# A change to a kernel

A Trainium2 kernel in raw Bass. Each change is traced through the code before it is run; then its result is given, and at the end why.

## The inputs

From the reference program:

~~~python
kernel_name = 'mk_vit_tower_d1_tok_img256_r4_ecae91'
~~~

The reference program's inputs, by name, type and shape:

~~~text
x: float32 [32, 64, 64, 1]
L0_tok_p_w: float32 [3, 32]
L0_tok_p_b: float32 [32]
L0_tok_fw1: float32 [4, 32, 32, 12, 12, 2]
L0_tok_fw2: float32 [4, 32, 32, 12, 12, 2]
L0_tok_w_w: float32 [4, 32, 32]
L0_tok_w_b: float32 [4, 32]
L0_tok_bn_g: float32 [4, 32]
L0_tok_bn_b: float32 [4, 32]
L0_tok_q_w: float32 [32, 1]
L0_tok_q_b: float32 [1]
L0_attn_W_qkv: float32 [192, 64]
L0_attn_b_qkv: float32 [192]
L0_attn_kln_w: float32 [16, 1, 4]
L0_attn_kln_b: float32 [16, 1, 4]
L0_attn_vln_w: float32 [16, 1, 4]
L0_attn_vln_b: float32 [16, 1, 4]
L0_attn_W_proj: float32 [64, 64]
L0_attn_b_proj: float32 [64]
L0_ffn_Wr: float32 [64, 64]
L0_ffn_br: float32 [64]
L0_ffn_W1: float32 [64, 64, 128]
L0_ffn_b1: float32 [64, 128]
L0_ffn_W2: float32 [64, 128, 64]
L0_ffn_b2: float32 [64, 64]
~~~

## The kernel

This version passes the check below. Parts that the changes do not touch are left out, as marked.

~~~python
import concourse.bass as bass
from concourse import mybir
from contextlib import ExitStack
import numpy as np
B, S, CH, LAYERS = 32, 64, 32, 4
QG, JN = 4, 8
KX, KY = 24, 12
KG = KX // QG
GM = KG * KY * 2
NPIX = S * S
CW = 512
NC = NPIX // CW
YF = KY * 2
XB = 4
EPS = 1e-5
# ... lines 16 to 21 stand in the diff
    y, ky = np.arange(S, dtype=f), np.arange(KY, dtype=f)
    kx = np.array(list(range(12)) + list(range(52, 64)), dtype=f)
    cy, sy = np.cos(two_pi * np.outer(y, ky)), np.sin(two_pi * np.outer(y, ky))
# ... lines 25 to 28 left out
    fyw = np.zeros((QG, 32, 2, 2, 16), f)
# ... lines 30 to 33 left out
    txs = np.zeros((QG, 32, 2, 2, S), f)
# ... lines 35 to 37 left out
    tyx = np.zeros((2, 2, 2, 4, QG, 2, S), f)
# ... lines 39 to 65 left out
    out = dict(tri=tri, pid=pid, fxs=fxs.reshape(128, 128), fyw=fyw.reshape(128, 64), txs=txs.reshape(128, 256), tyx=tyx.reshape(128, 128),
               ident=np.eye(128), avg=avg, grid=grid, mask=mask, iota=iota,
               f1=f1.reshape(128, 96), f2=f2.reshape(128, 24), gs=gs.reshape(12, GM), tyl=tyl.reshape(128, 128), txl=txl.reshape(128, 256))
    return {k: np.ascontiguousarray(v.astype(np.float32)) for k, v in out.items()}
def vit_tower(nc, x, lift_w, fw, w_w, scales, q_w, q_b, W_qkv, b_qkv, kln_w, kln_b, vln_w, vln_b,
# ... lines 71 to 77 left out
    with ctx:
        def sb(name, shape, dt=fp32):
            return ctx.enter_context(nc.sbuf_tensor(name, shape, dt))
        def sem(name):
            return ctx.enter_context(nc.semaphore(name))
        big = sb("big", [128, JN, NPIX])
        pool_ = sb("pool", [128, 18432])
        modes, work = pool_[:, 0:9216], pool_[:, 9216:18432]
        spec = pool_[:, 3072:9216].rearrange("p (k x b) -> p k x b", k=6, x=32)
        wslot = [pool_[:, n:n + 1536] for n in (0, 1536, 9216, 10752)]
        vt = pool_[:, 9216:15360].rearrange("p (s n) -> p s n", s=3)
        dx = pool_[:, 15360:17408].rearrange("p (q c f) -> p q c f", q=QG, c=16)
        ysp = pool_[:, 12288:18432].rearrange("p (k r c b) -> p k r c b", k=3, r=2, c=CH)
        zt = pool_[:, 3072:11264].rearrange("p (s x n) -> p s x n", s=2, x=32)
        stats = pool_[:, 11264:11648].rearrange("p (n s) -> p n s", s=6)
        pix = pool_[:, 0:2048].rearrange("p (s n) -> p s n", s=2)
# ... lines 94 to 101 left out
        wlate = [pool_[:, n:n + 1536] for n in (9216, 10752, 12288, 13824)]
        wlast = [pool_[:, 0:1536], pool_[:, 1536:3072]] + wlate
        vlow = [pool_[:, n:n + 1024] for n in (15360, 16384, 1536, 10752, 12288, 13824)]
# ... lines 105 to 110 stand in the diff
        flat = big[:, :, :].rearrange("p j n -> p (j n)")
        pos = [0]
        def tail(n, rows=128):
            pos[0] += n
            return flat[0:rows, pos[0] - n:pos[0]]
        TT = 16
# ... lines 117 to 123 left out
        mx, ixf, gate = tail(128), tail(128), tail(64)
        acc = tail(1024)
        first, second, chosen = tail(1024), tail(1024), tail(512).bitcast(bf16)
        before = tail(17 * 64)
        pos_ = xc[:, 0:1024]
        ntile, base = tail(64), tail(64)
# ... lines 130 to 136 stand in the diff
        ysel = [gl, lg]
        assert pos[0] <= JN * NPIX
        wpos = [0]
        def tailw(n, rows):
            wpos[0] += n
            return modes[0:rows, wpos[0] - n:wpos[0]]
# ... lines 143 to 145 left out
        w2_all = [pool_[:, 9216 + n * 64:9280 + n * 64] for n in range(EXPERTS)]
        w1_all = [pool_[:, 13312 + n * 128:13440 + n * 128] for n in range(EXPERTS // 2)]
        w2_all += [modes[:, 1024 + n * 65:1088 + n * 65] for n in range(SLOT_TILES - EXPERTS)]
        w1_all += [modes[:, 3104 + n * 128:3232 + n * 128] for n in range((SLOT_TILES - EXPERTS) // 2)]
        w12 = modes[:, 1024:3104].rearrange("p (n c) -> p n c", c=65)
        b1_first = modes[:, 5152:5216]
        b1_all = [b1_first[:, n:n + 1] for n in range(EXPERTS)] + [w12[:, n, 64:65] for n in range(SLOT_TILES - EXPERTS)]
        qscaled = sb("qscaled", [128, 32])
        shift = pool_[:, 12032:12160]
# ... lines 155 to 158 left out
        slot = sb("slot", [128, 32], mybir.dt.uint32)
# ... lines 160 to 162 left out
        ident, avg = sb("ident", [128, 128]), sb("avg", [128, 128])
        liftt = sb("liftt", [128, 32])
        params = sb("params", [128, LAYERS, PCOLS])
        cur = sb("cur", [128, PCOLS])
        spare = params[:, 0:3, :].rearrange("p l n -> p (l n)")
# ... lines 168 to 174 stand in the diff
        qcol = sb("qcol", [128, 32])
        qb2 = sb("qb", [128, 2])
        qb, qbias = qb2[:, 0:1], qb2[:, 1:2]
        banks = ctx.enter_context(nc.psum_tensor("banks", [128, 4096], fp32))
        pairs = [banks[:, n * 1024:(n + 1) * 1024] for n in range(4)]
        PA, PB, PC, PD = [[p[:, 0:512], p[:, 512:1024]] for p in pairs]
# ... lines 181 to 194 left out
        marks_set = sem("marks_set")
        wl_in = [sem(f"wl_in{n}") for n in range(4)]
        g_done, gs_ready, t1_full, t1_taken, ex_full = (sem("g_done"), sem("gs_ready"), sem("t1_full"), sem("t1_taken"),
# ... lines 198 to 204 stand in the diff
        stat_done = sem("stat_done")
        bn_chain, bn_mm, bn_sq, bn_done = sem("bn_chain"), sem("bn_mm"), sem("bn_sq"), sem("bn_done")
        pool_past, dve_past, pe_past = sem("pool_past"), sem("dve_past"), sem("pe_past")
        out_sent, q_prep = sem("out_sent"), sem("q_prep")
# ... lines 209 to 211 left out
        var_ready, std_ready, sq_ready = sem("var_ready"), sem("std_ready"), sem("sq_ready")
        kv_full, q_full, qt_ready, kv_taken, kv_ready = (sem("kv_full"), sem("q_full"), sem("qt_ready"),
                                                         sem("kv_taken"), sem("kv_ready"))
        kvm_full, kvm_ready, att_full, rt_ready = sem("kvm_full"), sem("kvm_ready"), sem("att_full"), sem("rt_ready")
        proj_full, gelu_ready, lg_full = sem("proj_full"), sem("gelu_ready"), sem("lg_full")
        dif_ready, exp_ready, comb_ready = sem("dif_ready"), sem("exp_ready"), sem("comb_ready")
        ct_full, ct_ready, bias_full = sem("ct_full"), sem("ct_ready"), sem("bias_full")
# ... lines 219 to 231 stand in the diff
        CL = CI + CF
        M_XY, M_Z = 1024, 0
        STEPS = 6
        GROUPS = SLOT_TILES // 4
        NFIRST = 16 * (4 + QG)
        NCONST = 16 * (5 * QG + 5 + 1)
        XJ = 16 * QG
        block = ctx.enter_context(nc.Block())
        @block.sync
        def _(sp):
# ... lines 242 to 250 left out
            sp.dma_start(ident[:, :], c_ident).then_inc(first_in, 16)
# ... lines 252 to 287 left out
            for dst, src in ((fxs, c_fxs), (fyw, c_fyw), (txs, c_txs), (tyx, c_tyx), (avg, c_avg)):
                sp.dma_start(dst[:, :], src).then_inc(consts_in, 16)
# ... lines 290 to 317 left out
            sp.dma_start(wlt, w_last).then_inc(low_in, 16)
            sp.dma_start(tyl, c_tyl).then_inc(low_in, 16)
            sp.wait_ge(v_full, 5)
            sp.dma_start(txl, c_txl).then_inc(low_in, 16)
            sp.wait_ge(bn_done, LAYERS)
            for dst, src in ((wqkv[0:64, :], W_qkv), (wqkv[64:65, :], b_qkv.rearrange("(a n) -> a n", a=1)),
# ... lines 324 to 326 left out
                sp.dma_start(dst, src).then_inc(tail_in, 16)
            for n, src in enumerate((kln_w, vln_w, kln_b, vln_b)):
                sp.dma_start(lnwb[:, n * 64:(n + 1) * 64],
                             src.rearrange("h (a o) d -> a (h o d)", a=1).broadcast_to([128, 64])).then_inc(tail_in, 16)
            pv = pixels_out.rearrange("(q j) (h r n) -> r q j h n", q=QG, h=2, r=4)
            for j in range(JN):
                sp.wait_ge(b_free, B0 + LAYERS * BL - BF + j * 2 + 4)
                for r in range(4):
                    sp.dma_start(pv[r][:, j], proj[r * 32:r * 32 + QG, j, :, :]).then_inc(pixels_sent[j // 4], 16)
            for h in range(2):
                sp.wait_ge(pixels_sent[h], 256)
                for q in range(QG):
                    sp.dma_start(res[q * 32:(q + 1) * 32, h * 512:(h + 1) * 512].rearrange("p (j n) -> p j n", j=4),
                                 pixels_out[q * JN + h * 4:q * JN + h * 4 + 4].rearrange("j (xp n) -> xp j n", xp=32)).then_inc(res_in, 16)
            sp.wait_ge(low_full, 1)
            for n in range(4):
                sp.dma_start(pool_[:, 9216 + n * 2048:11264 + n * 2048], w_first[:, n * 2048:(n + 1) * 2048]).then_inc(first_sent, 16)
# ... lines 344 to 368 stand in the diff
            marks += [(g * 32, g * 32 + 32, 14, 1.0 - 2.0 * (g % 2)) for g in range(QG)]
            for n, (r0, r1, c, value) in enumerate(marks):
# ... lines 371 to 378 left out
            nz = SLOT_TILES * 64 // 2
            pool.memset(big[:, 0, 0:nz], 0.0).then_inc(zeroed, 1)
            pool.wait_ge(zeroed, 5)
            for h in range(2):
                pool.dma_start(slots_x[h * SLOT_TILES * 64:(h + 1) * SLOT_TILES * 64, :].rearrange("(p r) n -> p (r n)", p=128),
# ... lines 384 to 387 left out
            for n, (dst, value) in enumerate(fills):
# ... lines 389 to 392 left out
            for k in range(2):
                pool.wait_ge(slot_ready, k + 1)
# ... lines 395 to 411 stand in the diff
            act.wait_ge(consts_in, NCONST)
            def forward(l):
# ... lines 414 to 421 left out
            def inverse(l):
                def u_out(p, c, a):
                    full, free, P = ((c_full, c_free, PC), (d_full, d_free, PD))[a]
# ... lines 425 to 453 left out
            def mixed_out(k):
                y = vlow[k].rearrange("p (b n) -> p b n", n=32)
                for v in range(2):
                    o = (k % 3) * 1024 + v * 512
                    act.wait_ge(v_taken, 2 * k + v + 1)
                    act.activation(y[:, :, v * 12:v * 12 + 12], banks[:, o:o + 384].rearrange("p (x b) -> p b x", b=B),
                                   ACT.Copy).then_inc(v_copied, 1)
# ... lines 461 to 480 left out
            def xt_out(n):
                for b in range(4):
                    act.wait_ge(xt_full, n * 4 + b + 1)
                    act.activation(xt[0:64, b * 512:(b + 1) * 512], (PB + PC)[b][0:64, :], ACT.Copy).then_inc(xt_ready, 1)
            deviation(1, 1.0, TT)
            xt_out(0)
            for b in range(4):
                act.wait_ge(kv_taken, b + 1)
                act.activation(sq[:, b * 512:(b + 1) * 512], xc[:, b * 512:(b + 1) * 512], ACT.Square).then_inc(sq_ready, 1)
            for b in range(4):
                act.wait_ge(q_full, b + 1)
                act.activation(qt[:, b * 512:(b + 1) * 512], (PC + PD)[b][0:64, :], ACT.Copy).then_inc(qt_ready, 1)
            deviation(2, 1.0 / 3, 512)
            act.preload_act_table(ACT.Gelu)
            for b in range(2):
                act.wait_ge(proj_full, b + 1)
                act.activation(gl[:, b * 512:(b + 1) * 512], PA[b][:, :], ACT.Gelu).then_inc(gelu_ready, 1)
# ... lines 498 to 501 left out
            act.activation(gate[:, 16:32], gate[:, 0:16], ACT.Exp).then_inc(exp_ready, 1)
            def turned(g):
                act.wait_ge(xg_turned, g + 1)
                if g > 1:
                    act.wait_ge(hid_full, g - 1)
                act.activation(xgt[:, g % 2, :], PA[g % 2][:, 0:256], ACT.Copy).then_inc(xgt_ready, 1)
# ... lines 508 to 519 left out
            for g in range(GROUPS):
                if g + 2 < GROUPS:
                    turned(g + 2)
                if g + 1 < GROUPS:
                    if (g + 1) * 4 >= EXPERTS:
                        act.wait_ge(wd_in[g + 1 - EXPERTS // 4], 128)
                    units(g + 1)
        @block.vector
        def _(dve):
            for s, n in ((a_free, 2), (b_free, 2), (c_free, 2), (d_free, 2), (v_free, 4)):
                dve.sem_inc(s, n)
            def forward(l):
# ... lines 532 to 540 left out
                def rows_out(j):
# ... lines 542 to 552 left out
                    dve.sem_inc(dx_ready, 1)
                def spectra_out(j):
# ... lines 555 to 557 left out
                    src = P[:, :].rearrange("p (h n) -> p h n", h=2)[:, :, 0:384].rearrange("p h (m c) -> p m h c", c=16)
                    dst = spec.rearrange("p k x (j q) -> p j q k x", q=QG)[:, j]
                    dve.transpose(dst, src).then_inc(free, 1)
# ... lines 561 to 567 left out
            def mixing(l):
                dve.tensor_copy(cur[:, :], params[:, l, :]).then_inc(cur_ready, 1)
                for n, base in ((1, 1024), (0, 2560), (2, 0)):
                    dve.wait_ge(m_full, 2 * l + 1 + n // 2)
                    P = banks[:, base:base + 1536]
                    src = bass.AP(P.tensor, P.offset, [P.ap[0], [1, 64], [512, 2], [64, 16]])
                    dve.transpose(ysp[:, n].rearrange("p r c b -> p (r c) b"), src).then_inc(m_free, 1)
            def inverse(l):
                def turn(p, h):
# ... lines 577 to 580 left out
                    P = banks[:, 0:2048]
                    src = P.rearrange("p (g k n) -> p n k g", g=QG, k=8)
                    dst = zt[:, p % 2].rearrange("p x (q c) -> p c q x", q=QG)[:, h * 16:(h + 1) * 16]
                    dve.transpose(dst, src).then_inc(z_free, 1)
                def take(p, c, a):
                    dve.wait_ge((c_free, d_free)[a], C0 + l * CL + p * NC + c + 3)
                    src = big[:, 2 * p + a, :].rearrange("p (h k n) -> p k h n", h=2, k=NC)[:, c]
                    dve.bn_stats(stats[:, (2 * p + a) * NC + c, :], src).then_inc(stat_done, 1)
# ... lines 589 to 596 left out
            def norm(l):
                n = [0]
                def step(ins):
                    n[0] += 1
                    ins.then_inc(bn_chain, 1)
                    dve.wait_ge(bn_chain, l * 8 + n[0])
                dve.wait_ge(stat_done, (l + 1) * JN * NC)
                dve.sem_inc(dve_past, 1)
# ... lines 605 to 611 left out
                dve.tensor_scalar(bn[:, 4:5], PD[0][:, 1:2], EPS, None, ALU.add).then_inc(bn_sq, 1)
# ... lines 613 to 618 left out
                dve.sem_inc(bn_done, 1)
            dve.wait_ge(first_in, NFIRST)
            dve.tensor_tensor(lsel.rearrange("p (m c) -> p m c", m=24), liftr.unsqueeze(1).to_broadcast([24, 24, CH]),
                              ident[0:24, 0:24].unsqueeze(2).to_broadcast([24, 24, CH]), ALU.mult).then_inc(lsel_ready, 1)
# ... lines 623 to 628 left out
            dve.tensor_copy(gsum, PD[0][:, 0:GM]).then_inc(d_free, 1)
            for h in range(2):
                dve.wait_ge(c_full, h + 1)
                dve.tensor_copy(xsp[:, h * 384:(h + 1) * 384], PC[h][0:24, 0:384]).then_inc(c_free, 1)
            dve.wait_ge(d_free, 3)
            for k in range(6):
                full, free, P = ((a_full, a_free, pairs[0]), (b_full, b_free, pairs[1]))[k % 2]
                dve.wait_ge(full, 2 + k // 2 + 1)
                src = P[:, :].rearrange("p (h n) -> p h n", h=2)[:, :, 0:384].rearrange("p h (x b) -> p h x b", b=B)
                g = gsum[:, k * KX:(k + 1) * KX].rearrange("p (h x) -> p h x", h=2).unsqueeze(3).to_broadcast([128, 2, 12, B])
                dve.tensor_tensor(spec[:, k, 0:KX, :].rearrange("p (h x) b -> p h x b", h=2), src, g, ALU.add).then_inc(free, 1)
            dve.wait_ge(d_full, 2)
            dve.tensor_copy(lmix, PD[1][:, 0:128]).then_inc(d_free, 1)
            dve.wait_ge(d_free, 4)
            dve.sem_inc(lmix_ready, 1)
# ... lines 644 to 647 left out
            for l in range(1, LAYERS - 1):
# ... lines 649 to 651 left out
                if l == LAYERS - 2:
# ... lines 653 to 655 left out
                    dve.memset(spare[:, 368:389], 0.0).then_inc(col_zero, 1)
# ... lines 657 to 666 left out
            for g in range(QG):
                r = slice(g * 32, (g + 1) * 32)
                dve.tensor_copy(gram[r, :], PD[1][r, (g % 2) * 32:(g % 2 + 1) * 32]).then_inc(gs_ready, 1)
            dve.tensor_scalar(qg, qcol[:, :], cur[:, 129:130], None, ALU.mult)
            def plain_out(k):
                for v in range(2):
# ... lines 673 to 677 left out
                    dve.bn_stats(sx[:, 2 * k + v, :], banks[:, o:o + 384]).then_inc(x_taken, 1)
            def sum_out(k):
                dve.wait_ge(v_full, k + 1)
                for v in range(2):
                    o = (k % 3) * 1024 + v * 512
                    if k == 0 and v == 0:
                        dve.tensor_reduce(col[0][0:32], banks[0:32, 0:32], mybir.AxisListType.X, ALU.add).then_inc(mean_ready, 1)
                    dve.bn_stats(sv[:, 2 * k + v, :], banks[:, o:o + 384]).then_inc(v_taken, 1)
            y0 = pool_[0:64, 0:768].rearrange("p (x b) -> p x b", b=B)
            def line_sums():
                dve.wait_ge(v_copied, 2)
# ... lines 689 to 703 left out
            dve.tensor_tensor(gw.rearrange("p (g o) -> p g o", g=QG), PD[1][0:32, 64:192].rearrange("p (g o) -> p g o", g=QG),
                              cur[0:32, 0:32].unsqueeze(1).to_broadcast([32, QG, 32]), ALU.mult).then_inc(t1_taken, 1)
# ... lines 706 to 727 left out
            then(dve.tensor_tensor(col[8], col[8], PD[1][:, 192:193], ALU.add))
# ... lines 729 to 734 left out
            dve.scalar_tensor_tensor(bn[:, 4:5], PD[0][:, 401:402], K, bn[:, 3:4], ALU.mult, ALU.add).then_inc(bn_sq, 1)
            dve.wait_ge(bn_sq, 2 * LAYERS)
            then(dve.reciprocal(bn[:, 6:7], bn[:, 5:6]))
            dve.tensor_scalar(qs, qg, bn[:, 6:7], None, ALU.mult).then_inc(q_prep, 1)
            then(dve.tensor_tensor(bn[:, 8:9], bn[:, 6:7], cur[:, 129:130], ALU.mult))
            then(dve.tensor_tensor(bn[:, 2:3], bn[:, 2:3], cur[:, 128:129], ALU.add))
            then(dve.tensor_tensor(bn[:, 7:8], bn[:, 2:3], bn[:, 8:9], ALU.mult))
# ... lines 742 to 756 stand in the diff
                            banks[:, 2048:4096].rearrange("p (q n) -> p q n", q=QG)[:, :, 0:256]).then_inc(tl_ready, 1)
            n = [0]
            def step(ins):
                n[0] += 1
                ins.then_inc(tail_chain, 1)
                dve.wait_ge(tail_chain, n[0])
            def spread(a, k):
                return a.unsqueeze(2).to_broadcast([a.shape[0], a.shape[1], k])
            def grouped(a, k):
                return a.rearrange("p (g k) -> p g k", k=k)
            def over_deviation(dst, groups, k):
                step(dve.reciprocal(red3[:, 0:groups], red3[:, 0:groups]))
                step(dve.tensor_tensor(grouped(dst, k), grouped(xc[:, 0:groups * k], k), spread(red3[:, 0:groups], k),
                                       ALU.mult))
            def normalise(src, dst, turn):
                c, w = grouped(xc[:, 0:1024], 64), grouped(sq[:, 0:1024], 64)
                step(dve.tensor_reduce(red[:, 0:TT], grouped(src, 64), mybir.AxisListType.X, ALU.add))
                step(dve.tensor_scalar(red[:, 0:TT], red[:, 0:TT], 1.0 / 64, None, ALU.mult))
# ... lines 775 to 778 left out
                dve.sem_inc(var_ready, 1)
# ... lines 780 to 793 left out
            dve.sem_inc(xn_ready, 1)
            for b in range(4):
                dve.wait_ge(kv_full, b + 1)
                dve.tensor_copy(xc[:, b * 512:(b + 1) * 512], (PA + PB)[b][:, :]).then_inc(kv_taken, 1)
            for b in range(4):
                dve.wait_ge(sq_ready, b + 1)
                step(dve.tensor_reduce(red2[:, b * 128:(b + 1) * 128], grouped(sq[:, b * 512:(b + 1) * 512], 4),
                                       mybir.AxisListType.X, ALU.add))
            dve.sem_inc(var_ready, 1)
# ... lines 803 to 805 left out
            for h in range(2):
                s_, r = slice(h * 1024, (h + 1) * 1024), red3[:, h * 256:(h + 1) * 256]
# ... lines 808 to 813 left out
                dve.sem_inc(kv_ready, 1)
            for q in range(QG):
                dve.wait_ge(kvm_full, q + 1)
                step(dve.tensor_tensor(grouped(kvm[:, q * 512:(q + 1) * 512], 64), grouped((PA + PB)[q][0:64, :], 64),
                                       mask.unsqueeze(1).to_broadcast([64, JN, 64]), ALU.mult))
            dve.sem_inc(kvm_ready, 1)
# ... lines 820 to 824 left out
            dve.wait_ge(gelu_ready, 2)
            step(dve.tensor_tensor(res, res, gl, ALU.add))
            normalise(res, xn, 3)
            dve.sem_inc(xn_ready, 1)
# ... lines 829 to 844 left out
            dve.sem_inc(chosen_ready, 1)
            step(dve.tensor_tensor(gate[:, 0:16], m8[:, :, 1], m8[:, :, 0], ALU.subtract))
            dve.sem_inc(dif_ready, 1)
# ... lines 848 to 866 left out
            dve.sem_inc(texf_ready, 1)
# ... lines 868 to 875 left out
            for n_, hot in enumerate((first, second)):
                step(dve.tensor_tensor(sq[:, 0:1024], pos_, hot, ALU.mult))
                s_ = slice(n_ * TT, (n_ + 1) * TT)
                step(dve.tensor_reduce(slotf[:, s_], grouped(sq[:, 0:1024], 64), mybir.AxisListType.X, ALU.add))
                step(dve.tensor_tensor(slotf[:, s_], slotf[:, s_], e8[:, :, n_], ALU.add))
                dve.tensor_copy(slot[:, s_], slotf[:, s_]).then_inc(slot_ready, 1)
            dve.wait_ge(texr_full, 1)
            dve.tensor_copy(texp[0:1, :], PD[0][0:1, 0:128]).then_inc(texp_ready, 1)
# ... lines 884 to 890 left out
            dve.sem_inc(comb_ready, 1)
# ... lines 892 to 899 left out
            def outputs(g):
                dve.wait_ge(yg_full, g + 1)
                if g > 3:
                    dve.wait_ge(yg_out[g % 4], g // 4 * 16)
                dve.tensor_copy(yg[:, g % 4, :], PC[g % 2][:, 0:256]).then_inc(yg_ready, 1)
            dve.wait_ge(first_sent, 80)
            units(0)
            for g in range(GROUPS):
                if g + 1 < GROUPS:
                    if (g + 1) * 4 >= EXPERTS:
                        dve.wait_ge(wd_in[g + 1 - EXPERTS // 4], 128)
                    units(g + 1)
                outputs(g)
            for b in range(4):
                dve.wait_ge(ct_full, b + 1)
                dve.tensor_copy(ct[:, b * 512:(b + 1) * 512], (PB + PC)[b][0:64, :]).then_inc(ct_ready, 1)
            for b in range(2):
# ... lines 917 to 930 stand in the diff
            for n in range(B // 2):
                P, full = ((PA, a_full), (PB, b_full))[n // 8]
# ... lines 933 to 936 left out
            pe.matmul(PD[0][:, 0:GM], liftg[:, :], gspec, start=True, stop=True).then_inc(d_full, 1)
            pe.wait_ge(a_free, 4)
            pe.wait_ge(b_free, 4)
            for h in range(2):
                for a in range(2):
                    o = a * KX * B + h * 384
                    mm = pe.matmul(PC[h][0:24, 0:384], f2[:, a, :], xk[:, o:o + 384], start=(a == 0), stop=(a == 1))
# ... lines 944 to 946 left out
            for k in range(6):
                full, free, P = ((a_full, a_free, PA), (b_full, b_free, PB))[k % 2]
# ... lines 949 to 957 left out
            def forward(l):
# ... lines 959 to 970 left out
                def rows(j):
# ... lines 972 to 974 left out
                    for h in range(2):
                        for g in range(4):
                            src = vt[:, (2 * j + g % 2) % 3, :].rearrange("p (x h c) -> p h x c", x=32, h=2)
# ... lines 978 to 985 left out
                def columns(j):
# ... lines 987 to 989 left out
                    for r in range(2):
                        for k in range(2):
                            for c in range(2):
                                m = slice(c * 64, (c + 1) * 64)
                                src = dx[m, :, :, r * 16 + k * 6:r * 16 + k * 6 + 6].rearrange("p q c f -> p q f c")
# ... lines 995 to 1036 left out
            def inverse(l, first):
                base = C0 + l * CL
                def spread(p, h):
                    pe.wait_ge(z_free, l * JN + 2 * p + h)
                    for t in range(2):
                        for r in range(2):
                            for a in range(2):
                                for g in range(QG):
                                    m, j = slice(g * 32, (g + 1) * 32), 2 * p + a
                                    o = (PA + PB)[g][a * 64:(a + 1) * 64, t * 192:(t + 1) * 192]
                                    last = pe.matmul(o, txs[m, r * 128 + t * 64:r * 128 + t * 64 + 64],
                                                     ysp[m, :, r, h * 16:(h + 1) * 16, j * 4:j * 4 + 4], start=(r == 0), stop=(r == 1))
                    last.then_inc(z_full, 1)
                def conv(p, c, a):
                    free, P = ((c_free, PC), (d_free, PD))[a]
                    pe.wait_ge(free, base + p * NC + c + 1)
                    src = big[:, 2 * p + a, :].rearrange("p (h k n) -> p k h n", h=2, k=NC)[:, c]
# ... lines 1054 to 1095 left out
            def norm(l):
                pe.wait_ge(bn_mm, l * 4 + 1)
                pe.matmul(PD[0][:, 0:1], avg[:, :], bn[:, 0:1], start=True, stop=True).then_inc(bn_mm, 1)
                pe.wait_ge(bn_mm, l * 4 + 3)
                pe.matmul(PD[0][:, 1:2], avg[:, :], bn[:, 3:4], start=True, stop=True).then_inc(bn_mm, 1)
# ... lines 1101 to 1109 left out
            def plain(k):
# ... lines 1111 to 1113 left out
                if k > 2:
                    pe.wait_ge(v_copied, 2 * k - 4)
# ... lines 1116 to 1138 left out
            pe.matmul(PD[1][0:32, 64:192], gram, cur[:, 0:128], start=True, stop=True).then_inc(t1_full, 1)
# ... lines 1140 to 1145 left out
            pe.matmul(PD[1][:, 192:193], gw, bn[0:32, 12:13], start=True, stop=True).then_inc(ex_full, 1)
            pe.wait_ge(mean_ready, 1)
            pe.matmul(PD[0][:, 400:401], avg[:, :], col[0], start=True, stop=True).then_inc(bn_mm, 2)
# ... lines 1149 to 1151 left out
            mixed(5)
            pe.wait_ge(bn_mm, 4 * LAYERS - 1)
            pe.matmul(PD[0][:, 401:402], avg[:, :], col[10], start=True, stop=True).then_inc(bn_mm, 1)
# ... lines 1155 to 1162 stand in the diff
                    if c % 4 == 0:
                        pe.wait_ge(b_free, j * 2 + b0 + c // 4 + 1)
# ... lines 1165 to 1179 stand in the diff
                    for q in range(QG):
                        m, o = slice(q * 32, (q + 1) * 32), (4 + q) * 512 + (j // 4) * 128
                        last = pe.matmul(banks[(j % 4) * 32:(j % 4) * 32 + 12, o:o + 128], xlow[m, j, r, :],
# ... lines 1183 to 1186 left out
            for h in range(2):
                for x2 in range(2):
                    for t in range(2):
                        for q in range(QG):
                            for i in range(4):
                                r, o = slice(i * 32, i * 32 + KY), i * 512 + h * 128 + x2 * 64
                                w = tlow.rearrange("p (q h t x k) -> p q h t k x", q=QG, h=2, t=2, k=2)[r, q, h, t, x2]
# ... lines 1194 to 1205 stand in the diff
            pe.wait_ge(ones_set, 2)
            pe.wait_ge(xt_ready, 4)
            for t in range(TT):
                last = pe.matmul((PA + PB)[t // 4][:, (t % 4) * 128:(t % 4 + 1) * 128], xt[:, t * 128:(t + 1) * 128],
                                 wqkv[:, 64:192], start=True, stop=True)
                if t % 4 == 3:
                    last.then_inc(kv_full, 1)
# ... lines 1213 to 1231 stand in the diff
                    o = (PC + PD)[j // 2][0:64, (j % 2) * 256:(j % 2 + 1) * 256]
                    last = pe.matmul(o.rearrange("p (x n) -> p x n", x=2)[:, :, q * 32:(q + 1) * 32],
# ... lines 1234 to 1236 left out
            for t in range(TT):
                if t % 4 == 0:
                    pe.wait_ge(rt_ready, t // 4 + 1)
                last = pe.matmul(PA[t // 8][:, (t % 8) * 64:(t % 8 + 1) * 64], rt[:, t * 128:(t + 1) * 128], wproj[:, :],
# ... lines 1241 to 1246 stand in the diff
            for t in range(TT):
                last = pe.matmul(PA[t // 8][:, (t % 8) * 64:(t % 8 + 1) * 64], xt[:, t * 128:(t + 1) * 128], wroute[:, :],
                                 start=True, stop=True)
# ... lines 1250 to 1253 left out
            for b in range(2):
                pe.matmul(PC[b][:, :], ones_m[:, :], chosen[:, b * 512:(b + 1) * 512], start=True, stop=True)
            for b in range(2):
                last = pe.matmul(PB[b][:, :], tri16[:, :], chosen[:, b * 512:(b + 1) * 512], start=True, stop=True)
            last.then_inc(tot_full, 1)
# ... lines 1259 to 1269 stand in the diff
                    pe.wait_ge(wd_in[g - EXPERTS // 4], 128)
                pe.wait_ge(xgt_ready, g + 1)
# ... lines 1272 to 1274 left out
                for k in range(4):
                    r, o = slice((k % 2) * 64, (k % 2 + 1) * 64), slice(k // 2 * 128, (k // 2 + 1) * 128)
                    last = pe.matmul((PB, PD)[g % 2][k % 2][:, o], w1_all[2 * g + k // 2][r, :], xgt[r, g % 2, o], start=True,
                                     stop=True)
                last.then_inc(hid_full, 1)
            def outputs(g):
# ... lines 1281 to 1284 left out
                for k in range(4):
                    last = pe.matmul(PC[g % 2][:, k * 64:(k + 1) * 64], hid[:, g % 2, k * 128:(k + 1) * 128], w2_all[4 * g + k],
# ... lines 1287 to 1292 stand in the diff
            for g in range(GROUPS):
                if g + 2 < GROUPS:
# ... lines 1295 to 1300 left out
            tokens_to_columns(comb, PB + PC, ct_full)
            pe.wait_ge(ct_ready, 4)
            for t in range(TT):
                last = pe.matmul(PD[t // 8][:, (t % 8) * 64:(t % 8 + 1) * 64], ct[:, t * 128:(t + 1) * 128], b2all[:, :],
# ... lines 1305 to 1373 left out
~~~

## The check

Each version is built for the chip and then run in the instruction-level simulator with its race detector on. The run must end, and the outputs must be finite and agree with the reference within bounds. A version can fail by a data race, a semaphore race, a deadlock, NaN or inf, wrong values, a read of memory that it has not written, or a refusal by the build. The simulator fills memory that was never written with NaN and refuses most reads of bytes that still belong to an earlier tile.

## Change 1, to the kernel above

~~~diff
--- before.py
+++ after.py
@@ -16,6 +16,8 @@
 EXPERTS, TOKENS = 64, B * S
 SLOT_TILES = 2 * TOKENS // 128 + EXPERTS
 PCOLS = 128 + 3
+XG = 8
+PARTS = (8, 4, 2, 2)
 def constants():
     f = np.float64
     two_pi = 2 * np.pi / S
@@ -105,6 +107,7 @@
         tyl, wlt, txl = pool_[:, 11776:11904], pool_[:, 11904:12032], pool_[:, 13312:13568]
         xlow = pool_[:, 14848:15040].rearrange("p (j r k) -> p j r k", j=JN, r=2)
         tlow = pool_[:, 17408:18432]
+        turned_p = pool_[:, 3072:4608]
         first_x = pool_[0:64, 17536:18304].rearrange("p (x b) -> p x b", b=B)
         pair = pool_[0:64, 768:1152].rearrange("p (k b) -> p k b", k=12)
         wflat = modes[:, 4608:9216]
@@ -130,7 +133,7 @@
         run = [tail(128), tail(128)]
         slotf, texf = tail(32), tail(1)
         ones_m = tail(64).bitcast(bf16)
-        xg = wflat[:, 3072:4096].rearrange("p (s n) -> p s n", s=4)
+        xg = modes[:, 5632:7680].rearrange("p (s n) -> p s n", s=XG)
         xgt = tail(512).rearrange("p (s n) -> p s n", s=2)
         hid = tail(1024).rearrange("p (s n) -> p s n", s=2)
         yg = tail(1024).rearrange("p (s n) -> p s n", s=4)
@@ -168,7 +171,7 @@
         sx = spare[:, 0:72].rearrange("p (u s) -> p u s", s=6)
         sv = spare[:, 72:144].rearrange("p (u s) -> p u s", s=6)
         gram, gw = spare[:, 144:176], spare[0:32, 176:304]
-        minus_p = spare[:, 389:393]
+        minus_p = pool_[:, 15040:15072]
         qs, qg = spare[:, 304:336], spare[:, 336:368]
         col = [spare[:, 368 + n:369 + n] for n in range(21)]
         bn = sb("bn", [128, 16])
@@ -198,7 +201,7 @@
                                                         sem("ex_full"))
         x_full, x_taken, m_turn, v_copied = (sem("x_full"), sem("x_taken"), sem("m_turn"), sem("v_copied"))
         v_full, v_taken, col_zero, mean_ready = sem("v_full"), sem("v_taken"), sem("col_zero"), sem("mean_ready")
-        low_in, p_full, p1_full, p1_ready = sem("low_in"), sem("p_full"), sem("p1_full"), sem("p1_ready")
+        low_in, p_full, p1_full, p1_ready, p1_turned = sem("low_in"), sem("p_full"), sem("p1_full"), sem("p1_ready"), sem("p1_turned")
         tl_full, tl_ready, low_full = sem("tl_full"), sem("tl_ready"), sem("low_full")
         cur_ready = sem("cur_ready")
         qbias_ready = sem("qbias_ready")
@@ -219,13 +222,13 @@
         slots_zeroed, chosen_ready, tot_full = sem("slots_zeroed"), sem("chosen_ready"), sem("tot_full")
         texf_ready, texr_full, texp_ready, slot_ready = (sem("texf_ready"), sem("texr_full"), sem("texp_ready"),
                                                          sem("slot_ready"))
-        scattered = sem("scattered")
+        scattered, mostly_sent = sem("scattered"), sem("mostly_sent")
         first_sent, wd_in = sem("first_sent"), [sem(f"wd_in{s}") for s in range((SLOT_TILES - EXPERTS) // 4)]
-        xg_in, yg_out = [sem(f"xg_in{s}") for s in range(4)], [sem(f"yg_out{s}") for s in range(4)]
+        xg_in, yg_out = [sem(f"xg_in{s}") for s in range(XG)], [sem(f"yg_out{s}") for s in range(4)]
         xg_turned, xgt_ready, hid_full, hid_ready = sem("xg_turned"), sem("xgt_ready"), sem("hid_full"), sem("hid_ready")
         odd_ready = sem("odd_ready")
         yg_full, yg_ready = sem("yg_full"), sem("yg_ready")
-        gathered, sum_ready = [sem("gathered0"), sem("gathered1")], sem("sum_ready")
+        gathered, sum_ready = [sem(f"gathered{s}") for s in range(len(PARTS))], sem("sum_ready")
         A0, B0, C0, D0 = 5, 5, 2, 2
         AL, BL, BF = JN, JN, JN
         CI, CF = 32, JN // 2
@@ -344,25 +347,32 @@
             sp.dma_start(b1_first, w_first[:, 8192:8256]).then_inc(first_sent, 16)
             def tokens(g):
                 src = slots_x[g * 512:(g + 1) * 512, :].rearrange("(k p) n -> p k n", k=4)
-                sp.dma_start(xg[:, g % 4, :].rearrange("p (k n) -> p k n", k=4), src).then_inc(xg_in[g % 4], 16)
+                sp.dma_start(xg[:, g % XG, :].rearrange("p (k n) -> p k n", k=4), src).then_inc(xg_in[g % XG], 16)
             sp.wait_ge(texp_ready, 1)
             es = nc.values_load_multi_w_load_instructions(texp[0:1, 0:SLOT_TILES - EXPERTS],
                                                           engines=(mybir.EngineType.SP,), min_val=0,
                                                           max_val=EXPERTS - 1)[1]
-            for n in range(SLOT_TILES - EXPERTS):
+            def further(n):
                 r, e = slice((n % 2) * 64, (n % 2 + 1) * 64), bass.ds(es[n], 1)
                 sp.dma_start(w12[:, n, :], w_two[e, :, :].rearrange("e p n -> (e p) n")).then_inc(wd_in[n // 4], 16)
                 sp.dma_start(w1_all[EXPERTS // 2 + n // 2][r, :], w_one[e, :, :].rearrange("e p n -> (e p) n")).then_inc(wd_in[n // 4], 16)
+            for n in range(16):
+                further(n)
             sp.wait_ge(scattered, 32 * 16)
             for g in range(GROUPS):
-                if g > 3:
-                    sp.wait_ge(xg_turned, g - 3)
+                if g >= XG:
+                    sp.wait_ge(xg_turned, g - XG + 1)
                 tokens(g)
-            sp.wait_ge(sum_ready, 2)
-            for q in range(QG):
-                sp.dma_start(out[q * JN:(q + 1) * JN].rearrange("j (xp x) y -> xp j (x y)", x=2),
-                             acc[q * 32:(q + 1) * 32, :].rearrange("p (j n) -> p j n", j=JN)).then_inc(out_sent, 16)
-            sp.wait_ge(out_sent, 64)
+                if 4 <= g < 20:
+                    further(g + 12)
+            t = 0
+            for part, count in enumerate(PARTS):
+                sp.wait_ge(sum_ready, part + 1)
+                for q in range(QG):
+                    sp.dma_start(out[q * JN + t // 2:q * JN + (t + count) // 2].rearrange("j (xp x) y -> xp j (x y)", x=2),
+                                 acc[q * 32:(q + 1) * 32, t * 64:(t + count) * 64].rearrange("p (j n) -> p j n", n=128)).then_inc(out_sent, 16)
+                t += count
+            sp.wait_ge(out_sent, 64 * len(PARTS))
         @block.gpsimd
         def _(pool):
             marks = [(0, 64, 13, 0.0), (64, 128, 13, 1.0), (0, 128, 12, 1.0)]
@@ -395,17 +405,22 @@
                 for t in range(TT):
                     pool.indirect_dma_start(slots_x, bass.IndirectOffsetOnAxis(ap=slot[:, k * TT + t:k * TT + t + 1], axis=0),
                                             xn[:, t * 64:(t + 1) * 64], None).then_inc(scattered, 16)
+                    if k * TT + t == 27:
+                        pool.sem_inc(mostly_sent, 1)
             for g in range(GROUPS):
                 pool.wait_ge(yg_ready, g + 1)
                 pool.dma_start(slots_y[g * 512:(g + 1) * 512, :].rearrange("(k p) n -> p k n", k=4),
                                yg[:, g % 4, :].rearrange("p (k n) -> p k n", k=4)).then_inc(yg_out[g % 4], 16)
             for s in range(4):
                 pool.wait_ge(yg_out[s], GROUPS // 4 * 16)
-            for t in range(TT):
-                for k in range(2):
-                    pool.indirect_dma_start(ysel[k][:, t * 64:(t + 1) * 64], None, slots_y,
-                                            bass.IndirectOffsetOnAxis(ap=slot[:, k * TT + t:k * TT + t + 1],
-                                                                      axis=0)).then_inc(gathered[t // 8], 16)
+            t = 0
+            for part, count in enumerate(PARTS):
+                for _ in range(count):
+                    for k in range(2):
+                        pool.indirect_dma_start(ysel[k][:, t * 64:(t + 1) * 64], None, slots_y,
+                                                bass.IndirectOffsetOnAxis(ap=slot[:, k * TT + t:k * TT + t + 1],
+                                                                          axis=0)).then_inc(gathered[part], 16)
+                    t += 1
         @block.scalar
         def _(act):
             act.wait_ge(marks_set, 7)
@@ -742,15 +757,18 @@
             then(dve.tensor_tensor(bn[:, 9:10], cur[:, 130:131], bn[:, 7:8], ALU.subtract))
             then(dve.scalar_tensor_tensor(bn[:, 9:10], cur[:, 128:129], bn[:, 8:9], bn[:, 9:10], ALU.mult, ALU.add))
             dve.wait_ge(p_full, 1)
+            dve.tensor_scalar(minus_p, PD[1][:, 208:240], -1.0, None, ALU.mult).then_inc(q_prep, 1)
             dve.tensor_copy(qscaled[:, :], PD[1][:, 208:240]).then_inc(q_prep, 1)
             dve.tensor_copy(shift, bn[:, 9:10].to_broadcast([128, 128])).then_inc(q_prep, 1)
             dve.sem_inc(bn_done, 1)
-            dve.tensor_scalar(minus_p, PD[1][:, 208:212], -1.0, None, ALU.mult).then_inc(q_prep, 1)
             dve.wait_ge(q_prep, 5)
             dve.tensor_scalar(qbias[:, :], PD[0][:, 402:403], qb[:, 0:1], None, ALU.add).then_inc(qbias_ready, 1)
             dve.wait_ge(p1_full, 1)
+            dve.transpose(turned_p[:, 0:1024], pairs[0]).then_inc(p1_turned, 1)
+            dve.transpose(turned_p[:, 1024:1536], PC[0]).then_inc(p1_turned, 1)
+            dve.wait_ge(p1_turned, 2)
             for r in range(2):
-                src = banks[:, 0:192].rearrange("p (j k h r) -> p r j h k", j=JN, k=6, h=2)[:, r]
+                src = turned_p.rearrange("p (k j m) -> p j m k", k=6, m=32)[:, :, r:r + 3:2]
                 dve.tensor_copy(xlow[:, :, r, :].rearrange("p j (h k) -> p j h k", h=2), src).then_inc(p1_ready, 1)
             dve.wait_ge(tl_full, 1)
             dve.tensor_copy(tlow.rearrange("p (q n) -> p q n", q=QG),
@@ -917,14 +935,16 @@
                 dve.wait_ge(bias_full, b + 1)
                 s_ = slice(b * 512, (b + 1) * 512)
                 step(dve.tensor_tensor(acc[:, s_], PD[b][:, :], res[:, s_], ALU.add))
-            for b in range(2):
-                s_ = slice(b * 512, (b + 1) * 512)
-                dve.wait_ge(gathered[b], 16 * 16)
+            t = 0
+            for part, count in enumerate(PARTS):
+                s_, t0 = slice(t * 64, (t + count) * 64), t
+                dve.wait_ge(gathered[part], count * 32)
                 for k, g0 in ((0, 48), (1, 32)):
                     y = grouped(ysel[k][:, s_], 64)
-                    step(dve.tensor_tensor(y, y, spread(gate[:, g0 + b * 8:g0 + b * 8 + 8], 64), ALU.mult))
+                    step(dve.tensor_tensor(y, y, spread(gate[:, g0 + t0:g0 + t0 + count], 64), ALU.mult))
                     step(dve.tensor_tensor(acc[:, s_], acc[:, s_], ysel[k][:, s_], ALU.add))
                 dve.sem_inc(sum_ready, 1)
+                t += count
         @block.tensor
         def _(pe):
             pe.wait_ge(images_in, 5 * 16)
@@ -1155,8 +1175,21 @@
             pe.wait_ge(low_in, 48)
             pe.wait_ge(q_prep, 1)
             pe.matmul(PD[1][:, 208:240], wlt, qs, start=True, stop=True).then_inc(p_full, 1)
-            pe.wait_ge(q_prep, 3)
             b0 = B0 + LAYERS * BL - BF
+            pe.wait_ge(v_copied, 12)
+            def low_part(k, q):
+                o = (0, 512, 2048)[k // 2] + (k % 2) * 256
+                return banks[q * 32:(q + 1) * 32, o:o + 256].rearrange("p (j n) -> p j n", j=JN)
+            for k in range(6):
+                for q in range(QG):
+                    v = vlow[k].rearrange("p (j q n) -> p q j n", j=JN, q=QG)[:, q]
+                    pe.matmul(low_part(k, q), qs, v, start=(k % 2 == 0), stop=False)
+            pe.wait_ge(q_prep, 4)
+            for k in range(6):
+                for q in range(QG):
+                    s_ = spec[:, k].rearrange("p x (j q) -> p q j x", q=QG)[:, q]
+                    last = pe.matmul(low_part(k, q), minus_p, s_, start=False, stop=(k % 2 == 1))
+            last.then_inc(p1_full, 1)
             pe.matmul(PD[0][:, 402:403], shift, qcol[:, 0:1], start=True, stop=True).then_inc(q_prep, 1)
             for j in range(JN):
                 for c in range(NC):
@@ -1165,15 +1198,6 @@
                     r = (c % 4) * 32
                     pe.matmul(PB[c // 4][r:r + 32, :], qscaled[:, :], big[:, j, c * CW:(c + 1) * CW], start=True,
                               stop=True).then_inc(v_free, 1)
-            pe.wait_ge(v_copied, 12)
-            pe.wait_ge(q_prep, 5)
-            for k in range(6):
-                for j in range(JN):
-                    o = banks[:, j * 24 + k * 4:j * 24 + k * 4 + 4]
-                    pe.matmul(o, vlow[k][:, j * 128:(j + 1) * 128], qs[:, 0:4], start=True, stop=False)
-                    for q in range(QG):
-                        last = pe.matmul(o[q * 32:(q + 1) * 32], spec[:, k, :, j * 4 + q], minus_p, start=False, stop=True)
-            last.then_inc(p1_full, 1)
             pe.wait_ge(p1_ready, 2)
             for j in range(JN):
                 for r in range(2):
@@ -1194,12 +1218,17 @@
                                 last = pe.matmul(banks[q * 32:(q + 1) * 32, o:o + 64], w, tyl[r, t * 64:(t + 1) * 64],
                                                  start=(t == 0), stop=(t == 1))
             last.then_inc(low_full, 1)
+            marks_bf = ident[:, :].bitcast(bf16)
+            def keep_busy(n, bank):
+                for _ in range(n):
+                    pe.matmul(bank[:, 256:512], marks_bf[:, 0:128], marks_bf[:, 0:256], start=True, stop=True)
             def tokens_to_columns(src, banks_, full):
                 for t in range(TT):
                     last = pe.transpose(banks_[t // 4][0:64, (t % 4) * 128:(t % 4 + 1) * 128], src[:, t * 64:(t + 1) * 64],
                                         ident[:, :])
                     if t % 4 == 3:
                         last.then_inc(full, 1)
+            keep_busy(48, PD[1])
             pe.wait_ge(xn_ready, 1)
             tokens_to_columns(xn, PB + PC, xt_full)
             pe.wait_ge(tail_in, 15 * 16)
@@ -1213,19 +1242,24 @@
             for b in range(4):
                 pe.matmul((PC + PD)[b][0:64, :], wqkv[:, 0:64], xt[:, b * 512:(b + 1) * 512], start=True,
                           stop=True).then_inc(q_full, 1)
+            pe.wait_ge(kv_taken, 1)
+            keep_busy(24, PA[0])
+            pe.wait_ge(sq_ready, 4)
+            keep_busy(40, PA[0])
+            pe.wait_ge(kv_taken, 4)
             for h in range(2):
                 pe.wait_ge(kv_ready, h + 1)
-                for q in range(QG):
-                    r = slice(q * 32, (q + 1) * 32)
-                    for j in range(h * 4, h * 4 + 4):
-                        for x2 in range(2):
-                            o = (j * 2 + x2) * 128
+                for j in range(h * 4, h * 4 + 4):
+                    for x2 in range(2):
+                        for q in range(QG):
+                            r, o = slice(q * 32, (q + 1) * 32), (j * 2 + x2) * 128
                             last = pe.matmul((PA + PB)[q][0:64, j * 64:(j + 1) * 64], kv[r, o:o + 64],
                                              kv[r, o + 64:o + 128], start=(x2 == 0), stop=(x2 == 1))
-                    if h == 1:
-                        last.then_inc(kvm_full, 1)
+                            if j == JN - 1 and x2 == 1:
+                                last.then_inc(kvm_full, 1)
+            pe.wait_ge(qt_ready, 4)
+            keep_busy(16, PD[1])
             pe.wait_ge(kvm_ready, 1)
-            pe.wait_ge(qt_ready, 4)
             for j in range(JN):
                 for q in range(QG):
                     qv = qt[:, j * 256:(j + 1) * 256].rearrange("p (x n) -> p x n", x=2)[:, :, q * 32:(q + 1) * 32]
@@ -1241,6 +1275,8 @@
                                  start=True, stop=True)
                 if t % 8 == 7:
                     last.then_inc(proj_full, 1)
+            pe.wait_ge(gelu_ready, 2)
+            keep_busy(60, PD[1])
             pe.wait_ge(xn_ready, 2)
             tokens_to_columns(xn, PB + PC, xt_full)
             pe.wait_ge(xt_ready, 8)
@@ -1259,11 +1295,12 @@
             pe.wait_ge(texf_ready, 1)
             pe.matmul(PD[0][0:1, 0:128], texf[:, 0:1], ident[:, :], start=True, stop=True).then_inc(texr_full, 1)
             def turn(g):
-                pe.wait_ge(xg_in[g % 4], g // 4 * 16 + 16)
                 if g > 1:
                     pe.wait_ge(xgt_ready, g - 1)
+                    keep_busy(4, PA[g % 2])
+                pe.wait_ge(xg_in[g % XG], g // XG * 16 + 16)
                 for k in range(2):
-                    last = pe.transpose(PA[g % 2][:, k * 128:(k + 1) * 128], xg[:, g % 4, k * 128:(k + 1) * 128], ident[:, :])
+                    last = pe.transpose(PA[g % 2][:, k * 128:(k + 1) * 128], xg[:, g % XG, k * 128:(k + 1) * 128], ident[:, :])
                 last.then_inc(xg_turned, 1)
             def hidden(g):
                 if g * 4 >= EXPERTS:
@@ -1287,6 +1324,8 @@
                                      start=True, stop=True)
                 last.then_inc(yg_full, 1)
             pe.wait_ge(first_sent, 80)
+            pe.wait_ge(mostly_sent, 1)
+            keep_busy(48, PA[0])
             turn(0)
             turn(1)
             hidden(0)
~~~

### Trace

1. Hunks in diff order.
 - Constants `XG = 8` and `PARTS = (8, 4, 2, 2)`.
 - `turned_p` = `pool_[:, 3072:4608]`.
 - `xg` moves to `modes[:, 5632:7680]`, eight slots of 256.
 - `minus_p` moves to `pool_[:, 15040:15072]` and is 32 wide.
 - Semaphores: `p1_turned` and `mostly_sent` are new; `xg_in` goes to 8 and `gathered` to 4.
 - SP: `further(n)` is split, the token ring has 8 slots, and the output leaves in four parts.
 - Pool: `mostly_sent` after scatter 27, and gathers by part.
 - DVE: `minus_p` is made earlier, and two transposes feed `xlow`.
 - DVE: final sums by part.
 - PE: the low-part product is reoriented into banks 0, 1 and 4 and put before the projection.
 - PE: `keep_busy` in PD[1], PA[0] and PA[g%2].
 - PE: the kv loop is reordered and the `turn` waits are changed.

2. `minus_p` storage. Columns 15040:15072 lie in `wlast[5]` (13824:15360), after `xlow` (ends 15040) and before `vlow[0]` (15360). Could DVE overwrite weights that are still being read? DVE writes after `wait_ge(p_full, 1)`. PE increments `p_full` on a matmul issued after `mixed(5)`, and the Trainium skill's TensorE page says matmuls complete in program order. The later overwrite by `w1_all` (13312:17408) comes from a DMA behind `low_full`, after the last use. Closed.

3. `q_prep` values. `qs` gives 1, `minus_p` 2, `qscaled` 3, `shift` 4. PE waits for 4 before the `minus_p` matmuls, and only then increments to 5 with the shift matmul. DVE waits for 5. Each threshold has one possible set of increments, and the projection's `qscaled` is covered by 4.
 Is there a cycle? PE needs `v_copied` 12 from ACT (6 x 2) and 4 from DVE, and DVE reaches 4 needing only `p_full`. No cycle.

4. Low-part PSUM. `low_part` offsets for k = 0..5 are 0, 256, 512, 768, 2048, 2304, with 256 columns each, so each bank holds two.
 k=0 has start=True and clears the bits of bank 0 in quadrant q. k=1 has start=False: are stale bits there added onto? The clear covers the whole 2 KiB bank in that quadrant and k=0 sets only columns 0:256, so k=1 overwrites. The second pass is start=False everywhere and adds in both halves; no start falls between. stop=True comes at odd k, last in each bank and quadrant.
 ACT's last reads (k=5, offset 2048) precede `v_copied` 12, and ACT itself waited on DVE's `v_taken`. No printed reader remains in banks 0, 1 or 4. DVE meanwhile reads PD[1], another bank.

5. Shapes and values. lhsT `qs` is [128,32], so M=32 at partitions q*32. The moving `v` is [128,8,32] with steps 128 and 1; `s_` is [128,8,32] with steps 4 and 32. Output is row q*32+c, column (j,n).
 Columns n = 24..31 are not written by `mixed_out` (it writes 0:24). Are they new reads? The removed matmul used all of `vlow[k][:, j*128:(j+1)*128]`, and its rows 24..31 also went into the K=32 `xlow` product. The same bytes are read in both versions; their fill is in left-out lines.

6. Transpose. `pairs[0]` is 1024 columns = (k 0..3, j, 32), and PC[0] is 512 = k 4, 5. Each 32x32 block turns in place, giving row q*32+n, column (k,j,c). The view `r:r+3:2` picks c = r and r+2, matching the old index h*2+r. The destination is [p,8,2,6] and the source [p,8,2,6].
 All 1536 columns are written before `p1_turned` 2, and `turned_p` is read after that wait. Its overlap with `spec` (3072:9216) is safe because `p1_full` sits on the last `spec` matmul. The tail weights start at modes 0; their end is left out, but the `w12` area at 1024 bounds a sensible layout.
 PE's concurrent projection writes PB only. Its next writes to banks 4..7 follow `p1_ready` 2.

7. `xg`. `w1_all` extras end at 3104 + 16*128 = 5152, `b1_first` ends at 5216, and `xg` is 5632:7680. Other views of `wflat` may be in left-out lines, so their lifetimes cannot be confirmed.
 Ring: g=8 waits `xg_turned` 1, g=12 waits 5, g=23 waits 16. PE waits `xg_in[g%8]` at 16, 32, 48. Each slot's next DMA is issued only after its turn, hence after PE's wait, so each semaphore has one transfer in flight.

8. `further`. SLOT_TILES = 96, so n runs 0..31: 16 first, then g+12 for g=4..19 gives 16..31. Each `wd_in` gets 8 DMAs = 128. Group 20 needs n=16..19, issued beside tokens 4..7; group 23 needs n=28..31, issued by g=19, where SP waits only for `xg_turned` 12. No cycle.

9. `keep_busy`. `ident` fp32 bitcast is [128,256] bf16 holding 0.0 and 1.0: finite, legal operands, 256 fp32 output columns in one bank. Bank conflicts, place by place:
 - PD[1] before `xn_ready`: DVE's `tlow` copy reads bank 7. The `low_full` matmuls consume `tlow` first; their wait is in left-out lines beside it.
 - PA[0] after `kv_taken` 1: DVE has left bank 0 and reads banks 1..3.
 - PD[1] after `qt_ready` 4: ACT's fourth copy from bank 7 is complete.
 - PD[1] after `gelu_ready` 2: the attention result was consumed through `rt_ready` 4.
 - PA[0] before `turn(0)`: its logits were consumed before `chosen`.
 - PA[g%2] in `turn(g)`: `xgt_ready` g-1 means group g-2, the same bank, is copied. For g=2 that is 1, for g=23 it is 22.
 `sq_ready` 4 needs ACT and `kv_taken`, nothing behind PE's wait.

10. kv loop. Four row groups now interleave with no wait between them, and different row tiles of one mode that write the same quadrants must then not share a bank. Group q writes only (PA+PB)[q], so each bank has one row tile. Each x2 pair stays adjacent within its bank, so no other start intervenes. `kvm_full` rises at j=7, x2=1 for q=0..3, matching DVE's q+1. The moved `qt_ready` wait still precedes attention.

11. Tail. Gathers per part: count*2*16 = count*32, the awaited number, on a separate semaphore each. Gate slices run t0..t0+count within 16. Output rows t//2 cover 0:4, 4:6, 6:7, 7:8; `acc` columns match. `step` waits before each `sum_ready`. Total 4*64 = 256 = `64 * len(PARTS)`. DVE's later parts touch other columns.
 `mostly_sent` gets one increment and one wait.

12. No fault found. The riskiest new access is the split-bank accumulation with start only at even k, closed by `start=(k % 2 == 0)` and the whole-bank bit clear. The remaining doubt is possible unseen tenants of modes 5632:7680. The forecast is that the version passes.

Verdict before the run: it passes the check (chance of passing: 84 in 100).

### Result

The version passed the check. It also gave the right result on a Trainium2 chip.

## Why change 1 passed

A near version failed with a semaphore race:

~~~text
SemaphoreRace: PE (I-9524) waits for semaphore $206 scattered >= 480, which can be met by Pool (I-1018) (incremented it to 16), Pool (I-1021) (incremented it to 32), Pool (I-1024) (incremented it to 48), Pool (I-1027) (incremented it to 64), Pool (I-1030) (incremented it to 80), Pool (I-1033) (incremented it to 96), Pool (I-1036) (incremented it to 112), Pool (I-1039) (incremented it to 128), Pool (I-1042) (incremented it to 144), Pool (I-1045) (incremented it to 160), Pool (I-1048) (incremented it to 176), Pool (I-1051) (incremented it to 192), Pool (I-1054) (incremented it to 208), Pool (I-1057) (incremented it to 224), Pool (I-1060) (incremented it to 240), Pool (I-1063) (incremented it t [cut]
~~~

From that version to this one:

~~~diff
--- before.py
+++ after.py
@@ -223,5 +223,5 @@
         texf_ready, texr_full, texp_ready, slot_ready = (sem("texf_ready"), sem("texr_full"), sem("texp_ready"),
                                                          sem("slot_ready"))
-        scattered = sem("scattered")
+        scattered, mostly_sent = sem("scattered"), sem("mostly_sent")
         first_sent, wd_in = sem("first_sent"), [sem(f"wd_in{s}") for s in range((SLOT_TILES - EXPERTS) // 4)]
         xg_in, yg_out = [sem(f"xg_in{s}") for s in range(XG)], [sem(f"yg_out{s}") for s in range(4)]
@@ -406,4 +406,6 @@
                     pool.indirect_dma_start(slots_x, bass.IndirectOffsetOnAxis(ap=slot[:, k * TT + t:k * TT + t + 1], axis=0),
                                             xn[:, t * 64:(t + 1) * 64], None).then_inc(scattered, 16)
+                    if k * TT + t == 27:
+                        pool.sem_inc(mostly_sent, 1)
             for g in range(GROUPS):
                 pool.wait_ge(yg_ready, g + 1)
@@ -1323,5 +1325,5 @@
                 last.then_inc(yg_full, 1)
             pe.wait_ge(first_sent, 80)
-            pe.wait_ge(scattered, 30 * 16)
+            pe.wait_ge(mostly_sent, 1)
             keep_busy(48, PA[0])
             turn(0)
~~~

The easiest place to break was the new early start of PE's filler work, keyed to the scatters. Each of the 32 indirect DMAs carries `.then_inc(scattered, 16)`, for a full count of 512. The near version had PE `wait_ge(scattered, 30 * 16)`, which is 480. The message reports that this wait "can be met by" a long list of Pool increments. DMAs in flight together finish in no fixed order, so 480 does not name which of them have landed. The message gives the rule. The Trainium skill's DMA page supports it: DMAs are unordered across engines, and an intermediate count does not tell which bytes have landed.

This version waits on `mostly_sent`, which has one increment, `pool.sem_inc(mostly_sent, 1)`, placed once at `k * TT + t == 27`, so only that increment can meet the wait. It shows that 28 scatters were issued, not that they landed. That is enough, because the wait only times `keep_busy(48, PA[0])`, which reads `ident`. The data is guarded elsewhere: SP waits for `scattered` at `32 * 16`, the full sum, before any `tokens(g)`, and `turn(g)` waits on `xg_in`. Harm on a chip from the 480 wait: not run, and unlikely, since the same later waits guard the data.

The trace in hindsight. The forecast was right. Step 11 decided the point the near version failed on: "`mostly_sent` gets one increment and one wait". It did not say that the signal means issue only, nor that SP's full wait of 512 protects the tokens. Recounted: the ring waits 1, 5 and 16, `wd_in` 128, `gathered` count*32, `out_sent` 256 and `q_prep` up to 5 all agree with the code. Steps 5, 6, 7 and 9 rested partly on left-out lines: the fill of columns 24 to 31, the end of the tail weights ("bounds a sensible layout" was a guess), possible other tenants of `wflat`, the wait of the `low_full` matmuls, and the readers of PA[0] before the filler ahead of `turn(0)`. The pass settles these doubts for the simulator, and the right result on the chip agrees.

To carry over. When a change makes an engine start before all of several concurrent DMAs have finished, check that it does not wait for a partial count of their shared completion semaphore, unless each increment that the wait leaves out is ordered after the wait or after the increments that it counts. A single issue-side increment may time work that needs none of the data, while the data keeps a wait for the full count.
